# A change to a kernel

A Trainium2 kernel in Tile for eight cores. Each change is traced through the code before it is run; then its result is given, and at the end why.

## The inputs

From the reference program:

~~~python
kernel_name = 'mk_prb_d1_jaxref_r8_b3f696'
~~~

The reference program's inputs, by name, type and shape, before any split over the cores:

~~~text
L0_attn_hidden_states: bfloat16 [16, 512, 128]
L0_attn_Wq: bfloat16 [128, 256]
L0_attn_Wk: bfloat16 [128, 256]
L0_attn_Wv: bfloat16 [128, 128]
L0_attn_Wo: bfloat16 [128, 128]
L0_ffn_gate_w: bfloat16 [8, 128]
L0_ffn_lb_bias: bfloat16 [8]
L0_ffn_expert_gate_w: bfloat16 [8, 64, 128]
L0_ffn_expert_up_w: bfloat16 [8, 64, 128]
L0_ffn_expert_down_w: bfloat16 [8, 128, 64]
L0_ffn_shared_gate_w: bfloat16 [128, 128]
L0_ffn_shared_up_w: bfloat16 [128, 128]
L0_ffn_shared_down_w: bfloat16 [128, 128]
~~~

## The kernel

This version passes the check below.

~~~python
from contextlib import ExitStack
import concourse.bass as bass
import concourse.tile as tile
from concourse import mybir
from concourse.libnrt import PhysicalAddress
from concourse.replica_groups import get_dma_mask_from_physical, logical_to_physical_core_id
F32 = mybir.dt.float32
BF = mybir.dt.bfloat16
AF = mybir.ActivationFunctionType
ALU = mybir.AluOpType
AX = mybir.AxisListType
GROUPS = [list(range(8))]
BIG = 1.0e30
def input_shard_spec():
    return {"L0_attn_hidden_states": (("core_a", "core_b", "hbm"), None, None)}
def kernel(tc, ins, outs):
    nc = tc.nc
    x = ins["L0_attn_hidden_states"]
    out = outs[0]
    with ExitStack() as st:
        cp = st.enter_context(tc.tile_pool(name="const", bufs=1))
        wp = st.enter_context(tc.tile_pool(name="work", bufs=2))
        pp = st.enter_context(tc.tile_pool(name="probs", bufs=3))
        ps = st.enter_context(tc.tile_pool(name="psum", bufs=1, space=bass.MemoryType.PSUM))
        st.enter_context(tc.manual_schedule())
        vec, act = nc.vector.tensor_copy, nc.scalar.copy
        def accbank(dt=F32):
            return ps.tile([128, 512 if dt == F32 else 1024], dt, name="acc", tag="acc", bufs=1)
        banks = [ps.tile([128, 512], F32, name=f"bk{k}") for k in range(7)]
        held = []
        def ms(dt=F32, hold=False):
            k = banks.pop(0)
            (held if hold else banks).append(k)
            return k[:] if dt == F32 else k[:].bitcast(BF)
        def unhold():
            banks.append(held.pop(0))
        xs = cp.tile([128, 2, 4, 128], BF, name="xs")
        xv = x.rearrange("b (p i) d -> p b i d", i=4)
        wq = cp.tile([128, 256], BF, name="wq")
        wk = cp.tile([128, 256], BF, name="wk")
        wv = cp.tile([128, 128], BF, name="wv")
        wo = cp.tile([128, 128], BF, name="wo")
        gw = cp.tile([8, 128], BF, name="gw")
        lb = cp.tile([128, 8], BF, name="lb")
        wgn = cp.tile([128, 5, 128], BF, name="wgn")
        wun = cp.tile([128, 5, 128], BF, name="wun")
        wdn = cp.tile([128, 5, 128], BF, name="wdn")
        nc.sync.dma_start(out=xs[:, 0], in_=xv[:, 0])
        nc.scalar.dma_start(out=wk[:], in_=ins["L0_attn_Wk"][:, :])
        nc.sync.dma_start(out=xs[:, 1], in_=xv[:, 1])
        nc.scalar.dma_start(out=wq[:], in_=ins["L0_attn_Wq"][:, :])
        nc.sync.dma_start(out=wv[:], in_=ins["L0_attn_Wv"][:, :])
        kpad = cp.tile([128, 2, 2, 8, 2, 64], BF, name="kpad")
        zt = cp.tile([128, 1024], BF, name="zt")
        def kzero(hf):
            nc.sync.dma_start(out=kpad[:, hf].rearrange("k p j c t -> k p (j c t)"), in_=zt[:].unsqueeze(1).broadcast_to([128, 2, 1024]))
        nc.sync.dma_start(out=gw[:], in_=ins["L0_ffn_gate_w"][:, :])
        nc.sync.dma_start(out=lb[:], in_=ins["L0_ffn_lb_bias"].rearrange("(o e) -> o e", o=1).broadcast_to([128, 8]))
        for t, a, g in ((wgn, "L0_ffn_expert_gate_w", "L0_ffn_shared_gate_w"), (wun, "L0_ffn_expert_up_w", "L0_ffn_shared_up_w")):
            nc.sync.dma_start(out=t[:, 4, :], in_=ins[g][:, :])
            nc.sync.dma_start(out=t[:, 0:4, :], in_=ins[a].rearrange("(c e) i h -> (e i) c h", e=2))
        def late_loads():
            kzero(1)
            nc.sync.dma_start(out=wdn[:, 0:4, :].rearrange("h c (e i) -> h (c e) i", e=2), in_=ins["L0_ffn_expert_down_w"].rearrange("e h i -> h e i"))
            nc.sync.dma_start(out=wdn[:, 4, :], in_=ins["L0_ffn_shared_down_w"][:, :])
            nc.sync.dma_start(out=wo[:], in_=ins["L0_attn_Wo"][:, :])
        ident = cp.tile([128, 128], BF, name="ident")
        md = cp.tile([128, 768], BF, name="md")
        c16 = cp.tile([128, 3, 128], BF, name="c16")
        onesf = cp.tile([128, 1], F32, name="onesf")
        sts = cp.tile([128, 16], F32, name="sts")
        onesb = cp.tile([128, 128], BF, name="onesb")
        vs = [cp.tile([128, 3, 8, 18], BF, name=f"vs{b}") for b in range(2)]
        cm = cp.tile([128, 2], F32, name="cm")
        emat = cp.tile([128, 4, 128], BF, name="emat")
        selT = cp.tile([128, 1024], BF, name="selT")
        vb = [cp.tile([128, 8, 8, 18], BF, name=f"vb{b}") for b in range(2)]
        pds = [cp.tile([128, 2, 8, 128], BF, name=f"pd{k}") for k in range(3)]
        mhalf = cp.tile([128, 4], F32, name="mhalf")
        ve = cp.tile([128, 8], F32, name="ve")
        half = cp.tile([1, 2, 128], F32, name="half")
        nc.vector.memset(md[:], 1.0)
        nc.gpsimd.memset(ident[:], 1.0)
        nc.gpsimd.affine_select(out=ident[:], in_=ident[:], pattern=[[-1, 128]], compare_op=ALU.is_equal, fill=0.0, base=0, channel_multiplier=1)
        for c in range(2):
            nc.vector.tensor_reduce(out=cm[:, c:c + 1], in_=ident[:].rearrange("k (p c f) -> k p c f", c=2, f=16)[:, :, c, :], axis=AX.XY, op=ALU.add)
        nc.vector.memset(vb[0][:], 0.0)
        for c in range(2):
            nc.vector.memset(vb[0][64 * c:64 * c + 64, :, :, 9 * c + 8], 1.0)
        nc.gpsimd.memset(zt[:].bitcast(F32), 0.0)
        for lo, w in ((0, 128), (512, 64)):
            for c in range(2):
                sl = md[64 * c:64 * c + 64, lo:lo + 4 * w].rearrange("p (k s) -> p k s", k=4)
                nc.gpsimd.affine_select(out=sl, in_=sl, pattern=[[0, 4], [1, w]], compare_op=ALU.is_ge, fill=0.0, base=0, channel_multiplier=-1)
        nc.gpsimd.memset(mhalf[:], -0.5)
        nc.gpsimd.memset(c16[:, 0, :], 16.0)
        nc.gpsimd.memset(c16[:, 2, 0:64], 0.0)
        nc.gpsimd.tensor_scalar(c16[:, 1, :], md[:, 0:128], 16.0, None, ALU.mult)
        nc.gpsimd.tensor_scalar(c16[:, 2, 64:128], md[:, 512:576], 16.0, None, ALU.mult)
        for k in range(3):
            nc.gpsimd.memset(pds[k][:, :, 4:8, 0:64], 0.0)
        def late_consts():
            nc.gpsimd.memset(vb[1][:].bitcast(F32), 0.0)
            for c in range(2):
                nc.gpsimd.memset(vb[1][64 * c:64 * c + 64, :, :, 9 * c + 8], 1.0)
        def mk_emat():
            act(emat[:].rearrange("k c (e f) -> k c e f", e=2), ident[:, 0:8].rearrange("k (c e) -> k c e", e=2).unsqueeze(3).broadcast_to([128, 4, 2, 64]))
        def late_consts2():
            nc.gpsimd.memset(selT[:].bitcast(F32), 0.0)
            nc.gpsimd.memset(onesf[:], 1.0)
            nc.gpsimd.memset(half[:], 0.0)
            nc.gpsimd.memset(half[:, 0, 0:64], 1.0)
            nc.gpsimd.memset(half[:, 1, 64:128], 1.0)
        nc.gpsimd.memset(onesb[:], 1.0)
        kzero(0)
        st6 = cp.tile([128, 8, 6], F32, name="st6")
        mv = cp.tile([128, 8, 2], F32, name="mv")
        rstd = cp.tile([128, 8], F32, name="rstd")
        nmr = cp.tile([128, 8], F32, name="nmr")
        xn = cp.tile([128, 8, 128], BF, name="xn")
        xnT = cp.tile([128, 1024], BF, name="xnT")
        xT = cp.tile([128, 1024], BF, name="xT")
        qT = cp.tile([128, 2, 1024], BF, name="qT")
        kT = cp.tile([128, 2, 2, 8, 2, 64], BF, name="kT")
        def kspread(b, ch):
            for pl in range(4):
                rows = slice(32 * pl, 32 * pl + 32)
                nc.sync.dma_start(out=kpad[rows, ch, pl % 2], in_=kT[rows, ch, b])
        sd = cp.tile([128, 4], F32, name="sd")
        epst = cp.tile([128, 1], F32, name="epst")
        nc.vector.memset(epst[:], 1e-5)
        nc.scalar.preload_act_table(AF.Sqrt)
        def stats(b):
            for i in range(4 * b, 4 * b + 4):
                nc.vector.bn_stats(out=st6[:, i, :], in_=xs[:, b, i % 4, :])
            for i in range(4 * b, 4 * b + 4):
                nc.vector.bn_aggr(out=mv[:, i, :], in_=st6[:, i, :])
            bs = slice(4 * b, 4 * b + 4)
            if b == 0:
                mk_emat()
                nc.scalar.activation(sd[:], mv[:, bs, 1], AF.Sqrt, bias=epst[:], scale=1.0)
                nc.scalar.preload_act_table(AF.Silu)
                nc.vector.reciprocal(rstd[:, bs], sd[:])
            else:
                nc.gpsimd.tensor_scalar(ve[:, bs], mv[:, bs, 1], 1e-5, None, ALU.add)
                nc.gpsimd.tensor_tensor(rstd[:, bs], ve[:, bs], mhalf[:], ALU.pow)
        def norm(b):
            bs = slice(4 * b, 4 * b + 4)
            for i in range(4 * b, 4 * b + 4):
                (nc.gpsimd if b else nc.vector).tensor_scalar(xn[:, i, :], xs[:, b, i % 4, :], mv[:, i, 0:1], rstd[:, i:i + 1], ALU.subtract, ALU.mult)
            if b == 0:
                nc.vector.scalar_tensor_tensor(nmr[:, bs], mv[:, bs, 0], -1.0, rstd[:, bs], ALU.mult, ALU.mult)
            else:
                nc.gpsimd.tensor_tensor(nmr[:, bs], mv[:, bs, 0], rstd[:, bs], ALU.mult)
                nc.gpsimd.tensor_scalar(nmr[:, bs], nmr[:, bs], -1.0, None, ALU.mult)
        def xnt(b):
            tp = ms(BF)
            for i in range(4):
                nc.tensor.transpose(tp[:, 128 * i:128 * i + 128], xn[:, 4 * b + i, :], ident[:])
            act(xnT[:, 512 * b:512 * b + 512].rearrange("k (p i) -> k p i", i=4), tp[:, 0:512].rearrange("k (i p) -> k p i", i=4))
        def kproj(b, ch):
            ts = slice(512 * b, 512 * b + 512)
            kp = [ms(), ms()]
            for k in kp:
                nc.tensor.matmul(k[:], wk[:, 128 * ch:128 * ch + 128], xnT[:, ts], start=True, stop=True)
            kv = [k[:].rearrange("k (j t) -> k j t", j=8) for k in kp]
            nc.vector.tensor_scalar(kT[:, ch, b, :, 0, :], kv[0], cm[:, 0:1], None, ALU.mult)
            nc.scalar.activation(kT[:, ch, b, :, 1, :], kv[1], AF.Copy, scale=cm[:, 1:2])
        def qproj(b, ch):
            t0 = 512 * b
            if b == ch == 0:
                for eng, lo in ((act, 0), (vec, 256)):
                    qp = ms()
                    nc.tensor.matmul(qp[:, 0:256], wq[:, 0:128], xnT[:, lo:lo + 256], start=True, stop=True)
                    eng(qT[:, 0, lo:lo + 256], qp[:, 0:256])
                return
            qp = ms()
            nc.tensor.matmul(qp[:], wq[:, 128 * ch:128 * ch + 128], xnT[:, t0:t0 + 512], start=True, stop=True)
            act(qT[:, ch, t0:t0 + 512], qp[:])
        def vproj(b):
            wvv = wv[:].rearrange("k (p c d) -> k p c d", c=2, d=8)
            for c in range(2):
                vp = ms()[64 * c:64 * c + 64, :].rearrange("t (j n) -> t j n", j=8)
                for j in range(8):
                    nc.tensor.matmul(vp[:, j, :], xnT[:, 512 * b + 64 * j:512 * b + 64 * j + 64], wvv[:, :, c, :], start=True, stop=True)
                (act if c else vec)(vb[b][64 * c:64 * c + 64, :, :, 9 * c:9 * c + 8], vp.rearrange("t j (p d) -> t j p d", p=8))
        def vsum(b):
            for i in range(3):
                nc.gpsimd.tensor_tensor(vs[b][:, i], vb[b][:, 2 * i], vb[b][:, 2 * i + 1], ALU.add)
                if i:
                    nc.gpsimd.tensor_tensor(vs[b][:, i], vs[b][:, i], vs[b][:, i - 1], ALU.add)
        gwT = cp.tile([128, 8], BF, name="gwT")
        lg = cp.tile([128, 8, 8], F32, name="lg")
        t2 = cp.tile([128, 8, 8], F32, name="t2")
        gs = cp.tile([128, 8], F32, name="gs")
        mx = cp.tile([128, 8, 8], F32, name="mx")
        stt = cp.tile([128, 8, 16], F32, name="stt")
        sg = cp.tile([128, 8, 8], F32, name="sg")
        dn = cp.tile([128, 8], F32, name="dn")
        selm = cp.tile([128, 8, 8], BF, name="selm")
        mine = cp.tile([1, 16], F32, name="mine")
        every = cp.tile([1, 8, 16], F32, name="every")
        tot = cp.tile([1, 16], F32, name="tot")
        wm = cp.tile([1, 8], F32, name="wm")
        wmc = cp.tile([128, 4], F32, name="wmc")
        sel = stt[:, :, 8:16]
        def r_g():
            tg = ms(BF)
            nc.tensor.transpose(tg[:, 0:8], gw[:], ident[0:8, 0:8])
            nc.scalar.copy(gwT[:], tg[:, 0:8])
        def r_gs():
            gp = ms()
            nc.tensor.matmul(gp[:, 0:8], onesb[:], gwT[:], start=True, stop=True)
            nc.scalar.copy(gs[:], gp[:, 0:8])
            nc.gpsimd.tensor_tensor(t2[:], gs[:].unsqueeze(1).broadcast_to([128, 8, 8]), nmr[:].unsqueeze(2).broadcast_to([128, 8, 8]), ALU.mult)
            nc.gpsimd.tensor_tensor(t2[:], t2[:], lb[:].unsqueeze(1).broadcast_to([128, 8, 8]), ALU.add)
        def r_x():
            tp = ms(BF)
            for i in range(8):
                nc.tensor.transpose(tp[:, 128 * i:128 * i + 128], xs[:, i // 4, i % 4, :], ident[:])
            nc.vector.tensor_copy(xT[:], tp[:, 0:1024])
        def r_l():
            lp = ms()
            for i in range(8):
                nc.tensor.matmul(lp[:, 8 * i:8 * i + 8], xT[:, 128 * i:128 * i + 128], gwT[:], start=True, stop=True)
            nc.vector.tensor_tensor(lg[:], lp[:, 0:64].rearrange("t (i e) -> t i e", i=8), rstd[:].unsqueeze(2).broadcast_to([128, 8, 8]), ALU.mult)
            nc.gpsimd.tensor_tensor(lg[:], lg[:], t2[:], ALU.add)
        def r_3():
            nc.scalar.activation(sg[:], lg[:], AF.Tanh, scale=0.5)
            for i in range(8):
                nc.vector.max(out=mx[:, i, :], in_=lg[:, i, :])
            nc.vector.tensor_tensor(sel, lg[:], mx[:, :, 1:2].broadcast_to([128, 8, 8]), ALU.is_ge)
            nc.gpsimd.tensor_scalar(selm[:], sel, 1.0, BIG, ALU.subtract, ALU.mult)
            nc.gpsimd.tensor_scalar(sg[:], sg[:], 0.5, 0.5, ALU.mult, ALU.add)
            nc.gpsimd.tensor_tensor(sg[:], sg[:], sel, ALU.mult)
        def r_3b():
            nc.vector.tensor_reduce(out=dn[:], in_=sg[:], axis=AX.X, op=ALU.add)
            nc.vector.tensor_scalar(dn[:], dn[:], 1e-8, None, ALU.add)
            nc.vector.reciprocal(dn[:], dn[:])
            nc.gpsimd.tensor_tensor(stt[:, :, 0:8], sg[:], dn[:].unsqueeze(2).broadcast_to([128, 8, 8]), ALU.mult)
        def r_4(b):
            tsel = ms(BF)
            for i in range(4):
                nc.tensor.transpose(tsel[0:8, 128 * i:128 * i + 128], selm[:, 4 * b + i, :], ident[:])
            act(selT[0:8, 512 * b:512 * b + 512].rearrange("k (p i) -> k p i", i=4), tsel[0:8, 0:512].rearrange("k (i p) -> k p i", i=4))
        def r_5a():
            nc.vector.tensor_reduce(out=sts[:], in_=stt[:].rearrange("t i f -> t f i"), axis=AX.X, op=ALU.add)
        def r_5b():
            sp = ms()
            nc.tensor.matmul(sp[0:1, 0:16], onesf[:], sts[:], start=True, stop=True)
            nc.vector.tensor_copy(mine[:], sp[0:1, 0:16])
        def r_6a():
            nc.vector.tensor_reduce(out=tot[:], in_=every[:].rearrange("p r f -> p f r"), axis=AX.X, op=ALU.add)
            nc.vector.tensor_scalar(tot[:, 8:16], tot[:, 8:16], 1.0, None, ALU.max)
            nc.vector.reciprocal(tot[:, 8:16], tot[:, 8:16])
            nc.vector.tensor_tensor(wm[:], tot[:, 0:8], tot[:, 8:16], ALU.mult)
        def r_6b():
            wmp = ms()
            wmv = wm[:].rearrange("p (c e) -> p e c", e=2)
            for e in range(2):
                nc.tensor.matmul(wmp[:, 0:4], half[:, e, :], wmv[:, e, :], start=(e == 0), stop=(e == 1))
            nc.vector.tensor_copy(wmc[:], wmp[:, 0:4])
            nc.gpsimd.tensor_tensor(wds[:], wdT[:, 0:4, :], wmc[:].unsqueeze(2).broadcast_to([128, 4, 128]), ALU.mult)
        def bcast(k, dst, src):
            inc = cc.remote_dma_broadcast_einops(dst, src, remote_sem=cc.sems[k], repeat="R p f -> S p R f")
            cc.wait_inc(cc.sems[k], inc, acquire=[dst])
        wgT = cp.tile([128, 5, 128], BF, name="wgT")
        wuT = cp.tile([128, 5, 128], BF, name="wuT")
        wdT = cp.tile([128, 5, 128], BF, name="wdT")
        wds = cp.tile([128, 4, 128], BF, name="wds")
        hT = cp.tile([128, 5, 1024], BF, name="hT")
        def wtr(d, src, eng, al=None):
            tw = (al or ms)(BF)
            for c in range(5):
                nc.tensor.transpose(tw[:, 128 * c:128 * c + 128], src[:, c, :], ident[:])
            eng(d[:].rearrange("p c f -> p (c f)"), tw[:, 0:640])
        def ffn(b, c):
            ts = slice(512 * b, 512 * b + 512)
            g, u = ms()[:], ms()[:]
            nc.tensor.matmul(g, wgT[:, c, :], xnT[:, ts], start=True, stop=(c == 4))
            if c < 4:
                nc.tensor.matmul(g, emat[:, c, :], selT[:, ts], start=False, stop=True)
            nc.tensor.matmul(u, wuT[:, c, :], xnT[:, ts], start=True, stop=True)
            sl = wp.tile([128, 512], BF, name="sl")
            nc.scalar.activation(sl[:], g, AF.Silu)
            nc.vector.tensor_tensor(hT[:, c, ts], u, sl[:], ALU.mult)
        ob = [cp.tile([128, 512], BF, name=f"ob{b}") for b in range(2)]
        allb = [cp.tile([128, 8, 512], BF, name=f"allb{b}") for b in range(2)]
        ats = [cp.tile([128, 4, 128], BF, name=f"at{b}") for b in range(2)]
        prs = {}
        accs = {}
        def mm(o, m, z, j, a, e):
            b, hf, par = m // 4, m // 2 % 2, m % 2
            t0 = 512 * b
            if m < 1:
                rows = slice(64 * z + 32 * par, 64 * z + 32 * par + 32)
                k_ = kT[rows, hf, b, j]
            else:
                rows = slice(64 * z, 64 * z + 64)
                k_ = kpad[rows, hf, par, j]
            nc.tensor.matmul(o, k_.rearrange("k c t -> k (c t)"), qT[rows, hf, t0 + a:t0 + e], start=True, stop=True, skip_group_check=True)
        def rr(m, k):
            r = [ms()[:], ms()[:]]
            if k < 2:
                parts = ((0, 384, k, 128, 512), (384, 512, k + 4, 384, 512))
            else:
                parts = ((0, 256, 2, 256, 512), (256, 512, 3, 256, 512))
            for lo, hi, j, a, e in parts:
                for z in range(2):
                    mm(r[z][:, lo:hi], m, z, j, a, e)
            if k == 0:
                prs[m] = pp.tile([128, 3, 2, 512], BF, name="pr"), pds[m % 3]
            for z in range(2):
                nc.scalar.activation(prs[m][0][:, k, z], r[z], AF.Square, bias=4.0, scale=1.0)
        def diag(m):
            ev = [ms()[:], ms()[:]]
            for q in range(4):
                for z in range(2):
                    mm(ev[z][:, 128 * q:128 * q + 128], m, z, 2 * q, 128 * q, 128 * q + 128)
            for z in range(2):
                y = pp.tile([128, 4, 128], BF, name=f"y{z}")
                nc.vector.scalar_tensor_tensor(y[:].rearrange("p k s -> p (k s)"), ev[z], 4.0, md[:, 0:512], ALU.add, ALU.mult)
                eng = nc.vector if (m in (0, 1) and z == 0) or m == 7 else nc.gpsimd
                eng.tensor_tensor(pds[m % 3][:, z, 0:4, :], y[:], y[:], ALU.mult)
        def odd(m):
            od = [ms()[:, 0:256], ms()[:, 0:256]]
            for q in range(4):
                for z in range(2):
                    mm(od[z][:, 64 * q:64 * q + 64], m, z, 2 * q + 1, 128 * q + 64, 128 * q + 128)
            yo = pp.tile([128, 2, 256], BF, name="yo")
            for z in range(2):
                nc.vector.scalar_tensor_tensor(yo[:, z], od[z], 4.0, md[:, 512:768], ALU.add, ALU.mult)
            yv = yo[:].rearrange("p z (k s) -> p z k s", k=4)
            (nc.vector if m == 7 else nc.gpsimd).tensor_tensor(pds[m % 3][:, :, 4:8, 64:128], yv, yv, ALU.mult)
        def av(m, z):
            b, hf, par = m // 4, m // 2 % 2, m % 2
            pl = 2 * z + par
            if par == 0 and z == 0:
                acc = accs[b, hf] = accbank()[:, 0:288].rearrange("t (i p n) -> t i p n", i=4, p=4)
                first = True
                for i in range(4):
                    if b or hf:
                        terms = [(0, vs[b][:, i - 1])] if i else []
                    else:
                        terms = [(0, vb[b][:, j]) for j in range(2 * i)]
                    terms += [(1, vb[b][:, 2 * i]), (2, vb[b][:, 2 * i + 1])]
                    for k, v in terms:
                        nc.tensor.matmul(acc[:, i].rearrange("t p n -> t (p n)"), c16[:, k, :], v[:, 4 * hf:4 * hf + 4, :].rearrange("t p n -> t (p n)"), start=first, stop=False, skip_group_check=True)
                        first = False
            acc = accs[b, hf]
            pr, pd = prs[m]
            def blk(j, i):
                if j // 2 == i:
                    return pd[:, z, 4 * (j % 2) + j // 2, :]
                if j < 2:
                    return pr[:, j, z, 128 * (i - 1):128 * i]
                if j < 4:
                    return pr[:, 2, z, 256 * (j - 2) + 128 * (i - 2):256 * (j - 2) + 128 * (i - 1)]
                return pr[:, j - 4, z, 384:512]
            for i in range(4):
                for j in range(2 * i + 2):
                    nc.tensor.matmul(acc[:, i, pl, :], blk(j, i), vb[b][:, j, 4 * hf + pl, :], start=False, stop=(j == 2 * i + 1), skip_group_check=True)
            if par == 1 and z == 1:
                src = acc
                if m < 7:
                    src = wp.tile([128, 4, 4, 18], F32, name="accs")
                    act(src[:], acc)
                def normalize():
                    rc = wp.tile([128, 4, 8], F32, name="rc")
                    av_ = src[:].rearrange("t i p (c n) -> t i (p c) n", c=2)
                    nc.vector.tensor_scalar(rc[:], av_[:, :, :, 8], 32e-9, None, ALU.add)
                    nc.vector.reciprocal(rc[:], rc[:])
                    nc.vector.tensor_tensor(
                        ats[b][:, :, 64 * hf:64 * hf + 64].rearrange("t i (q d) -> t i q d", d=8), av_[:, :, :, 0:8],
                        rc[:].unsqueeze(3).broadcast_to([128, 4, 8, 8]), ALU.mult)
                later.append(normalize)
        later = []
        fin = {}
        def fin_t(b):
            tp = ms(BF)
            for i in range(4):
                nc.tensor.transpose(tp[:, 128 * i:128 * i + 128], ats[b][:, i, :], ident[:])
            aT = fin[b, "a"] = wp.tile([128, 512], BF, name="aT")
            nc.vector.tensor_copy(aT[:], tp[:, 0:512])
        def fin_d(b, cs=(4, 0, 1, 2, 3)):
            first = (b, "o") not in fin
            if first:
                fin[b, "o"] = ms(hold=True)
            op = fin[b, "o"]
            for c in cs:
                w = wds[:, c, :] if c < 4 else wdT[:, 4, :]
                for i in range(4):
                    nc.tensor.matmul(op[:, 128 * i:128 * i + 128], hT[:, c, 512 * b + i:512 * b + 512:4], w, start=first, stop=False, skip_group_check=True)
                    first = False
        def fin_o(b):
            op, aT = fin[b, "o"], fin[b, "a"]
            for i in range(4):
                nc.tensor.matmul(op[:, 128 * i:128 * i + 128], aT[:, i:512:4], wo[:], start=False, stop=True, skip_group_check=True)
            nc.vector.tensor_tensor(ob[b][:], op[:], xs[:, b].rearrange("p i d -> p (i d)"), ALU.add)
            unhold()
        def ship(b):
            ov = out.rearrange("(r b) (p i) d -> p b r (i d)", b=2, i=4)[:, b]
            for arm in tc.SwitchCoreId([mybir.EngineType.Pool, mybir.EngineType.SP], n=128):
                rank = arm.logical % 8
                home = logical_to_physical_core_id(arm.logical - rank, arm.node_id_4)
                if rank:
                    dst = PhysicalAddress.from_phys(home, node_id=arm.node_id_4)
                    cc.remote_dma(allb[b][:, rank, :], ob[b][:], remote_sem=cc.sems[1 + b], pid=dst.pnc, routing_id=dst.rid, dma_engine_mask=get_dma_mask_from_physical(arm.pa.phys, home))
                else:
                    total = sum(bin(get_dma_mask_from_physical(logical_to_physical_core_id(arm.logical + r, arm.node_id_4), home)).count("1") for r in range(1, 8))
                    nc.sync.dma_start(out=ov[:, 0], in_=ob[b][:])
                    cc.wait_inc(cc.sems[1 + b], total, acquire=[allb[b][:]])
                    nc.sync.dma_start(out=ov[:, 1:8], in_=allb[b][:, 1:8])
        cc = st.enter_context(tc.collective(replica_groups=GROUPS, shared_outs=[every[:], allb[0][:], allb[1][:]], sems=3))
        wu = accbank()
        for _ in range(36):
            nc.tensor.matmul(wu[:, 0:128], ident[:], ident[:], start=True, stop=True)
        def warm(k):
            for _ in range(k):
                nc.tensor.matmul(wu[:], ident[:], xs[:, 0].rearrange("p i d -> p (i d)"), start=True, stop=True)
        stats(0)
        norm(0)
        stats(1)
        xnt(0)
        warm(3)
        kproj(0, 0)
        qproj(0, 0)
        warm(3)
        kspread(0, 0)
        late_loads()
        r_g()
        norm(1)
        fill = {
            0: ([lambda: vproj(0), lambda: warm(1)], [r_gs, r_x, late_consts], [lambda: kproj(0, 1), lambda: kspread(0, 1), lambda: warm(1)], []),
            1: ([lambda: qproj(0, 1), lambda: xnt(1)], [r_l, late_consts2], [r_3, lambda: wtr(wuT, wun, vec)], [lambda: wtr(wgT, wgn, act)]),
            2: ([lambda: kproj(1, 0), lambda: kspread(1, 0), lambda: qproj(1, 0)], [lambda: vsum(0)], [r_3b, lambda: ffn(0, 4)], []),
            3: ([lambda: r_4(0), lambda: vproj(1)], [r_5a], [lambda: ffn(0, 0)], [lambda: wtr(wdT, wdn, vec), r_5b]),
            4: ([lambda: ffn(0, 1)], [lambda: bcast(0, every[:], mine[:]), lambda: vsum(1)], [lambda: ffn(0, 2)], [lambda: r_4(1)]),
            5: ([lambda: kproj(1, 1), lambda: kspread(1, 1), lambda: qproj(1, 1)], [r_6a], [lambda: ffn(0, 3)], []),
            6: ([lambda: ffn(1, 4)], [r_6b], [lambda: ffn(1, 0)], [lambda: fin_t(0)]),
            7: ([lambda: ffn(1, 1)], [lambda: fin_d(0), lambda: fin_o(0)], [lambda: ffn(1, 2)], [lambda: ship(0), lambda: ffn(1, 3)]),
        }
        for m in range(8):
            f1, mid, f2, end = fill[m]
            rr(m, 0)
            diag(m)
            for g in f1:
                g()
            rr(m, 1)
            while later:
                later.pop()()
            for g in mid:
                g()
            if m:
                av(m - 1, 0)
            odd(m)
            rr(m, 2)
            for g in f2:
                g()
            if m:
                av(m - 1, 1)
            for g in end:
                g()
        fin_d(1)
        av(7, 0)
        av(7, 1)
        later.pop()()
        fin_t(1)
        fin_o(1)
        ship(1)
~~~

## The check

Each version is built for the chip and then run in the instruction-level simulator with its race detector on. The run must end, and the outputs must be finite and agree with the reference within bounds. A version can fail by a data race, a semaphore race, a deadlock, NaN or inf, wrong values, a read of memory that it has not written, or a refusal by the build. The simulator fills memory that was never written with NaN and refuses most reads of bytes that still belong to an earlier tile. Tile gives a tile its slot at its first write; tiles of one tag take their slots in the order in which the code first writes them, while other ready work may be reordered; a deadlock over slots is found when the kernel is built.

## Change 1, to the kernel above

~~~diff
--- before.py
+++ after.py
@@ -50,10 +50,10 @@
         nc.sync.dma_start(out=xs[:, 1], in_=xv[:, 1])
         nc.scalar.dma_start(out=wq[:], in_=ins["L0_attn_Wq"][:, :])
         nc.sync.dma_start(out=wv[:], in_=ins["L0_attn_Wv"][:, :])
-        kpad = cp.tile([128, 2, 2, 8, 2, 64], BF, name="kpad")
+        kpad = cp.tile([128, 2, 2, 2, 512], BF, name="kpad")
         zt = cp.tile([128, 1024], BF, name="zt")
         def kzero(hf):
-            nc.sync.dma_start(out=kpad[:, hf].rearrange("k p j c t -> k p (j c t)"), in_=zt[:].unsqueeze(1).broadcast_to([128, 2, 1024]))
+            nc.sync.dma_start(out=kpad[:, hf].rearrange("k p c t -> k p (c t)"), in_=zt[:].unsqueeze(1).broadcast_to([128, 2, 1024]))
         nc.sync.dma_start(out=gw[:], in_=ins["L0_ffn_gate_w"][:, :])
         nc.sync.dma_start(out=lb[:], in_=ins["L0_ffn_lb_bias"].rearrange("(o e) -> o e", o=1).broadcast_to([128, 8]))
         for t, a, g in ((wgn, "L0_ffn_expert_gate_w", "L0_ffn_shared_gate_w"), (wun, "L0_ffn_expert_up_w", "L0_ffn_shared_up_w")):
@@ -121,11 +121,19 @@
         xnT = cp.tile([128, 1024], BF, name="xnT")
         xT = cp.tile([128, 1024], BF, name="xT")
         qT = cp.tile([128, 2, 1024], BF, name="qT")
-        kT = cp.tile([128, 2, 2, 8, 2, 64], BF, name="kT")
+        kT = cp.tile([128, 2, 2, 512], BF, name="kT")
+        kM = cp.tile([128, 2, 512], BF, name="kM")
         def kspread(b, ch):
-            for pl in range(4):
-                rows = slice(32 * pl, 32 * pl + 32)
-                nc.sync.dma_start(out=kpad[rows, ch, pl % 2], in_=kT[rows, ch, b])
+            if b == ch == 0:
+                for pl in (1, 3):
+                    rows = slice(32 * pl, 32 * pl + 32)
+                    nc.sync.dma_start(out=kpad[rows, 0, 1], in_=kM[rows])
+                return
+            for par in range(2):
+                for z in range(2):
+                    for c in range(2):
+                        r = 64 * z + 32 * par + 16 * c
+                        nc.sync.dma_start(out=kpad[r:r + 16, ch, par, c], in_=kT[r:r + 16, ch, b])
         sd = cp.tile([128, 4], F32, name="sd")
         epst = cp.tile([128, 1], F32, name="epst")
         nc.vector.memset(epst[:], 1e-5)
@@ -158,15 +166,17 @@
             for i in range(4):
                 nc.tensor.transpose(tp[:, 128 * i:128 * i + 128], xn[:, 4 * b + i, :], ident[:])
             act(xnT[:, 512 * b:512 * b + 512].rearrange("k (p i) -> k p i", i=4), tp[:, 0:512].rearrange("k (i p) -> k p i", i=4))
-        def kproj(b, ch):
+        def kproj(b, ch, eng):
             ts = slice(512 * b, 512 * b + 512)
-            kp = [ms(), ms()]
+            kp = [ms() for _ in range(1 if b or ch else 2)]
             for k in kp:
                 nc.tensor.matmul(k[:], wk[:, 128 * ch:128 * ch + 128], xnT[:, ts], start=True, stop=True)
-            kv = [k[:].rearrange("k (j t) -> k j t", j=8) for k in kp]
-            nc.vector.tensor_scalar(kT[:, ch, b, :, 0, :], kv[0], cm[:, 0:1], None, ALU.mult)
-            nc.scalar.activation(kT[:, ch, b, :, 1, :], kv[1], AF.Copy, scale=cm[:, 1:2])
-        def qproj(b, ch):
+            if b or ch:
+                eng(kT[:, ch, b], kp[0])
+            else:
+                nc.vector.tensor_scalar(kM[:, 0], kp[0], cm[:, 0:1], None, ALU.mult)
+                nc.scalar.activation(kM[:, 1], kp[1], AF.Copy, scale=cm[:, 1:2])
+        def qproj(b, ch, eng_=act):
             t0 = 512 * b
             if b == ch == 0:
                 for eng, lo in ((act, 0), (vec, 256)):
@@ -176,7 +186,7 @@
                 return
             qp = ms()
             nc.tensor.matmul(qp[:], wq[:, 128 * ch:128 * ch + 128], xnT[:, t0:t0 + 512], start=True, stop=True)
-            act(qT[:, ch, t0:t0 + 512], qp[:])
+            eng_(qT[:, ch, t0:t0 + 512], qp[:])
         def vproj(b):
             wvv = wv[:].rearrange("k (p c d) -> k p c d", c=2, d=8)
             for c in range(2):
@@ -184,11 +194,17 @@
                 for j in range(8):
                     nc.tensor.matmul(vp[:, j, :], xnT[:, 512 * b + 64 * j:512 * b + 64 * j + 64], wvv[:, :, c, :], start=True, stop=True)
                 (act if c else vec)(vb[b][64 * c:64 * c + 64, :, :, 9 * c:9 * c + 8], vp.rearrange("t j (p d) -> t j p d", p=8))
+        drips = []
+        def drip(n=1):
+            for _ in range(min(n, len(drips))):
+                drips.pop(0)()
+        def flush():
+            drip(len(drips))
         def vsum(b):
-            for i in range(3):
-                nc.gpsimd.tensor_tensor(vs[b][:, i], vb[b][:, 2 * i], vb[b][:, 2 * i + 1], ALU.add)
-                if i:
-                    nc.gpsimd.tensor_tensor(vs[b][:, i], vs[b][:, i], vs[b][:, i - 1], ALU.add)
+            vp = vb[b][:, 0:6].rearrange("k (i o) p n -> k i o (p n)", o=2)
+            drips.append(lambda: nc.vector.tensor_tensor(vs[b][:].rearrange("k i p n -> k i (p n)"), vp[:, :, 0], vp[:, :, 1], ALU.add))
+            for i in (1, 2):
+                drips.append(lambda i=i: nc.vector.tensor_tensor(vs[b][:, i], vs[b][:, i], vs[b][:, i - 1], ALU.add))
         gwT = cp.tile([128, 8], BF, name="gwT")
         lg = cp.tile([128, 8, 8], F32, name="lg")
         t2 = cp.tile([128, 8, 8], F32, name="t2")
@@ -228,15 +244,19 @@
         def r_3():
             nc.scalar.activation(sg[:], lg[:], AF.Tanh, scale=0.5)
             for i in range(8):
-                nc.vector.max(out=mx[:, i, :], in_=lg[:, i, :])
-            nc.vector.tensor_tensor(sel, lg[:], mx[:, :, 1:2].broadcast_to([128, 8, 8]), ALU.is_ge)
+                drips.append(lambda i=i: nc.vector.max(out=mx[:, i, :], in_=lg[:, i, :]))
+            drips.append(lambda: nc.vector.tensor_tensor(sel, lg[:], mx[:, :, 1:2].broadcast_to([128, 8, 8]), ALU.is_ge))
+        def r_3p():
+            flush()
             nc.gpsimd.tensor_scalar(selm[:], sel, 1.0, BIG, ALU.subtract, ALU.mult)
             nc.gpsimd.tensor_scalar(sg[:], sg[:], 0.5, 0.5, ALU.mult, ALU.add)
             nc.gpsimd.tensor_tensor(sg[:], sg[:], sel, ALU.mult)
         def r_3b():
-            nc.vector.tensor_reduce(out=dn[:], in_=sg[:], axis=AX.X, op=ALU.add)
-            nc.vector.tensor_scalar(dn[:], dn[:], 1e-8, None, ALU.add)
-            nc.vector.reciprocal(dn[:], dn[:])
+            drips.append(lambda: nc.vector.tensor_reduce(out=dn[:], in_=sg[:], axis=AX.X, op=ALU.add))
+            drips.append(lambda: nc.vector.tensor_scalar(dn[:], dn[:], 1e-8, None, ALU.add))
+            drips.append(lambda: nc.vector.reciprocal(dn[:], dn[:]))
+        def r_3c():
+            flush()
             nc.gpsimd.tensor_tensor(stt[:, :, 0:8], sg[:], dn[:].unsqueeze(2).broadcast_to([128, 8, 8]), ALU.mult)
         def r_4(b):
             tsel = ms(BF)
@@ -250,10 +270,10 @@
             nc.tensor.matmul(sp[0:1, 0:16], onesf[:], sts[:], start=True, stop=True)
             nc.vector.tensor_copy(mine[:], sp[0:1, 0:16])
         def r_6a():
-            nc.vector.tensor_reduce(out=tot[:], in_=every[:].rearrange("p r f -> p f r"), axis=AX.X, op=ALU.add)
-            nc.vector.tensor_scalar(tot[:, 8:16], tot[:, 8:16], 1.0, None, ALU.max)
-            nc.vector.reciprocal(tot[:, 8:16], tot[:, 8:16])
-            nc.vector.tensor_tensor(wm[:], tot[:, 0:8], tot[:, 8:16], ALU.mult)
+            drips.append(lambda: nc.vector.tensor_reduce(out=tot[:], in_=every[:].rearrange("p r f -> p f r"), axis=AX.X, op=ALU.add))
+            drips.append(lambda: nc.vector.tensor_scalar(tot[:, 8:16], tot[:, 8:16], 1.0, None, ALU.max))
+            drips.append(lambda: nc.vector.reciprocal(tot[:, 8:16], tot[:, 8:16]))
+            drips.append(lambda: nc.vector.tensor_tensor(wm[:], tot[:, 0:8], tot[:, 8:16], ALU.mult))
         def r_6b():
             wmp = ms()
             wmv = wm[:].rearrange("p (c e) -> p e c", e=2)
@@ -283,6 +303,7 @@
             nc.tensor.matmul(u, wuT[:, c, :], xnT[:, ts], start=True, stop=True)
             sl = wp.tile([128, 512], BF, name="sl")
             nc.scalar.activation(sl[:], g, AF.Silu)
+            drip(1)
             nc.vector.tensor_tensor(hT[:, c, ts], u, sl[:], ALU.mult)
         ob = [cp.tile([128, 512], BF, name=f"ob{b}") for b in range(2)]
         allb = [cp.tile([128, 8, 512], BF, name=f"allb{b}") for b in range(2)]
@@ -294,11 +315,11 @@
             t0 = 512 * b
             if m < 1:
                 rows = slice(64 * z + 32 * par, 64 * z + 32 * par + 32)
-                k_ = kT[rows, hf, b, j]
+                k_ = kM[rows, :, 64 * j:64 * j + 64]
             else:
                 rows = slice(64 * z, 64 * z + 64)
-                k_ = kpad[rows, hf, par, j]
-            nc.tensor.matmul(o, k_.rearrange("k c t -> k (c t)"), qT[rows, hf, t0 + a:t0 + e], start=True, stop=True, skip_group_check=True)
+                k_ = kpad[rows, hf, par, :, 64 * j:64 * j + 64]
+            nc.tensor.matmul(o, k_, qT[rows, hf, t0 + a:t0 + e], start=True, stop=True, skip_group_check=True)
         def rr(m, k):
             r = [ms()[:], ms()[:]]
             if k < 2:
@@ -321,6 +342,7 @@
                 y = pp.tile([128, 4, 128], BF, name=f"y{z}")
                 nc.vector.scalar_tensor_tensor(y[:].rearrange("p k s -> p (k s)"), ev[z], 4.0, md[:, 0:512], ALU.add, ALU.mult)
                 eng = nc.vector if (m in (0, 1) and z == 0) or m == 7 else nc.gpsimd
+                drip(1)
                 eng.tensor_tensor(pds[m % 3][:, z, 0:4, :], y[:], y[:], ALU.mult)
         def odd(m):
             od = [ms()[:, 0:256], ms()[:, 0:256]]
@@ -330,6 +352,7 @@
             yo = pp.tile([128, 2, 256], BF, name="yo")
             for z in range(2):
                 nc.vector.scalar_tensor_tensor(yo[:, z], od[z], 4.0, md[:, 512:768], ALU.add, ALU.mult)
+                drip(3 if m == 1 else 1)
             yv = yo[:].rearrange("p z (k s) -> p z k s", k=4)
             (nc.vector if m == 7 else nc.gpsimd).tensor_tensor(pds[m % 3][:, :, 4:8, 64:128], yv, yv, ALU.mult)
         def av(m, z):
@@ -368,15 +391,16 @@
                 def normalize():
                     rc = wp.tile([128, 4, 8], F32, name="rc")
                     av_ = src[:].rearrange("t i p (c n) -> t i (p c) n", c=2)
-                    nc.vector.tensor_scalar(rc[:], av_[:, :, :, 8], 32e-9, None, ALU.add)
-                    nc.vector.reciprocal(rc[:], rc[:])
-                    nc.vector.tensor_tensor(
+                    drips.append(lambda: nc.vector.tensor_scalar(rc[:], av_[:, :, :, 8], 32e-9, None, ALU.add))
+                    drips.append(lambda: nc.vector.reciprocal(rc[:], rc[:]))
+                    drips.append(lambda: nc.vector.tensor_tensor(
                         ats[b][:, :, 64 * hf:64 * hf + 64].rearrange("t i (q d) -> t i q d", d=8), av_[:, :, :, 0:8],
-                        rc[:].unsqueeze(3).broadcast_to([128, 4, 8, 8]), ALU.mult)
+                        rc[:].unsqueeze(3).broadcast_to([128, 4, 8, 8]), ALU.mult))
                 later.append(normalize)
         later = []
         fin = {}
         def fin_t(b):
+            flush()
             tp = ms(BF)
             for i in range(4):
                 nc.tensor.transpose(tp[:, 128 * i:128 * i + 128], ats[b][:, i, :], ident[:])
@@ -423,7 +447,7 @@
         stats(1)
         xnt(0)
         warm(3)
-        kproj(0, 0)
+        kproj(0, 0, None)
         qproj(0, 0)
         warm(3)
         kspread(0, 0)
@@ -431,13 +455,13 @@
         r_g()
         norm(1)
         fill = {
-            0: ([lambda: vproj(0), lambda: warm(1)], [r_gs, r_x, late_consts], [lambda: kproj(0, 1), lambda: kspread(0, 1), lambda: warm(1)], []),
-            1: ([lambda: qproj(0, 1), lambda: xnt(1)], [r_l, late_consts2], [r_3, lambda: wtr(wuT, wun, vec)], [lambda: wtr(wgT, wgn, act)]),
-            2: ([lambda: kproj(1, 0), lambda: kspread(1, 0), lambda: qproj(1, 0)], [lambda: vsum(0)], [r_3b, lambda: ffn(0, 4)], []),
-            3: ([lambda: r_4(0), lambda: vproj(1)], [r_5a], [lambda: ffn(0, 0)], [lambda: wtr(wdT, wdn, vec), r_5b]),
+            0: ([lambda: vproj(0), lambda: warm(1)], [r_gs, r_x, late_consts], [lambda: kproj(0, 1, vec), lambda: kspread(0, 1), lambda: warm(1)], [lambda: qproj(0, 1)]),
+            1: ([lambda: xnt(1)], [r_l, late_consts2, r_3], [lambda: wtr(wuT, wun, vec)], [lambda: wtr(wgT, wgn, act), r_3p]),
+            2: ([lambda: kproj(1, 0, vec), lambda: kspread(1, 0), lambda: qproj(1, 0)], [r_3b], [lambda: vsum(0), lambda: ffn(0, 4)], [r_3c]),
+            3: ([lambda: r_4(0), lambda: vproj(1)], [flush, r_5a], [lambda: ffn(0, 0)], [lambda: wtr(wdT, wdn, vec), r_5b]),
             4: ([lambda: ffn(0, 1)], [lambda: bcast(0, every[:], mine[:]), lambda: vsum(1)], [lambda: ffn(0, 2)], [lambda: r_4(1)]),
-            5: ([lambda: kproj(1, 1), lambda: kspread(1, 1), lambda: qproj(1, 1)], [r_6a], [lambda: ffn(0, 3)], []),
-            6: ([lambda: ffn(1, 4)], [r_6b], [lambda: ffn(1, 0)], [lambda: fin_t(0)]),
+            5: ([lambda: kproj(1, 1, vec), lambda: kspread(1, 1), lambda: qproj(1, 1)], [r_6a], [lambda: ffn(0, 3)], []),
+            6: ([lambda: ffn(1, 4)], [flush, r_6b], [lambda: ffn(1, 0)], [lambda: fin_t(0)]),
             7: ([lambda: ffn(1, 1)], [lambda: fin_d(0), lambda: fin_o(0)], [lambda: ffn(1, 2)], [lambda: ship(0), lambda: ffn(1, 3)]),
         }
         for m in range(8):
@@ -465,6 +489,7 @@
         av(7, 0)
         av(7, 1)
         later.pop()()
+        flush()
         fin_t(1)
         fin_o(1)
         ship(1)
~~~

### Trace

1. The diff, in order.
- `kpad` becomes `[128, 2, 2, 2, 512]` (hf, par, c, token), and `kzero` flattens it as `(c t)`.
- `kT` becomes `[128, 2, 2, 512]`, and `kM` `[128, 2, 512]` is new (2 KiB per partition).
- `kspread` has two branches: two 32-row copies from `kM`, or eight 16-row copies from `kT`.
- `kproj` takes an engine and one PSUM bank, or two for (0,0). `qproj` gets an engine argument.
- `drips`, `drip` and `flush` are new. `vsum` moves from Pool to Vector and is queued.
- `r_3`, `r_3b`, `r_6a` and `normalize` queue their Vector work; `r_3p` and `r_3c` are new.
- `mm` passes a 3-D stationary operand.
- `ffn`, `diag` and `odd` call `drip`; `fin_t`, the tail and some `fill` lists flush.

2. `kpad` zeroing. `kpad[:, hf]` is [128, 2, 2, 512], flattened to [128, 2, 1024], which matches the `zt` broadcast. Every byte of each half is zeroed before any spread, since `kzero(0)` comes before `kspread(0, 0)` and `late_loads` before `kspread(0, 1)`.

3. Do the unmasked 16-row copies give the old masked values? `cm[:, c]` sums ident over `(p c f)` with f=16, so it is 1 where (k//16)%2 == c. The copy uses `r = 64 * z + 32 * par + 16 * c` and writes `kpad[r:r + 16, ch, par, c]`. For z=1, par=1, c=1, r=112 and 112//16=7 is odd, so c=1. The first trip has r=0 and c=0. Each row thus lands in its own c half, and the other half must hold zero. For ch=1 that zero comes from `kzero(1)`.

4. What of ch=0, where b=0 first copies all of `kM` into par 1? `kM[:, 0]` is scaled by `cm[:, 0:1]` and `kM[:, 1]` by `cm[:, 1:2]`, so the foreign half is a finite value times 0. Then `kspread(1, 0)` overwrites only the own halves and zeros remain in the others. Rows outside a par's 32-row band keep the zeros of `kzero`. The layout therefore stays block-masked for b=1.

5. Who writes what is read? m=0 reads `kM[rows, :, 64 * j:64 * j + 64]`, both halves written in `kproj(0, 0, None)`. m=1 reads par 1 of hf 0, filled from rows 32..63 and 96..127 of `kM`. m=2 and 3 read hf 1 from `kspread(0, 1)`; m=4 and 5 read hf 0 from `kspread(1, 0)`, issued in m=2 after all of m=1's reads; m=6 and 7 read hf 1 from `kspread(1, 1)`, issued in m=5 after m=3. `kT[:, 0, 0]` is never written, and no line reads it because the (0,0) branch returns. These tile accesses are tracked, so the copies wait for the earlier matmuls.

6. Is the new stationary operand legal? `kM[rows, :, 64j:64j+64]` is [32, 2, 64] with element steps 512 and 1: 128 columns, with partitions from dim 0 alone, as the Trainium skill's SBUF page requires. It cannot be flattened, since 512 is not 64, so the matmul sees two free dims. The output has 128 partitions in (c, t) order, as before. Moving operands with two free dims occur in `wvv[:, :, c, :]`; the stationary side is new in that form. The skill describes an operand as a start address with step/count pairs, which the pattern fits. A builder shape test is the only open point.

7. `kproj` elsewhere: `eng(kT[:, ch, b], kp[0])` is [128, 512] from [128, 512], a Vector read of PSUM into bf16 SBUF. One bank fewer is taken, and no view from `ms` lives across seven rotations.

8. Queue, m=1. `r_3` in mid pushes eight `max` and one `is_ge`, 9 in all. `odd(1)` drips 3 twice, leaving 3. `r_3p` at the end flushes `max` 6, `max` 7 and `is_ge`, then Pool reads `sel`. `lg` was completed in `r_l` before the pushes, and `i=i` binds each index.

9. m=2. `r_3b` pushes 3; `odd(2)` pops two; `vsum(0)` appends 3, giving 4; `ffn(0, 4)` pops the reciprocal. `r_3c` flushes the `vs[0]` work and then reads `dn`. The first reader of `vs[0]` is `av(2, 0)` in m=3 (hf=1). The view `vp[:, :, 0]` is [128, 3, 144], equal to the flattened `vs`, and the two later adds form the same prefix sums in the same order.

10. m=3 and 4. `normalize` of m=1 pushes 3 and mid's `flush` issues them. In m=4 `vsum(1)` pushes 3; `odd(4)` pops two and `ffn(0, 2)` one. `av(4, 0)` in m=5 is the first reader of `vs[1]`. `vproj(1)` wrote `vb[1]` in m=3.

11. m=5 and 6. `normalize` pushes 3, `r_6a` 4, so 7. `odd(5)` leaves 5, `ffn(0, 3)` 4, `diag(6)` 2, `ffn(1, 4)` 1, and mid's flush 0 before `r_6b` reads `wm`. `every` is read after the `acquire` in `bcast`. `fin_t(0)` in m=6 then finds both halves of `ats[0]` written.

12. m=7 and the tail. `normalize` of m=5 pushes 3; `odd(7)` pops two and `ffn(1, 2)` the last, so nothing enters `ship(0)`. After `av(7, 1)`, `later.pop()()` pushes 3, and `flush()` issues them before `fin_t(1)`.

13. Can delayed writes to `rc` or reads of `accs` close a slot cycle? Both have two slots in `wp`. The m=1 `accs` tile is last read in m=3, before the m=3 tile is written in m=4; the m=3 tile finishes in m=5, before m=6. `rc` tiles are first written in the same order as their calls. For m=7 `src` is the acc bank itself, with no later `accbank`. The queue only moves instructions later, always before their readers, so dependences still point backwards.

14. Neighbours on Vector: a drip between `y` and its square, or between `od` parts, touches none of those tiles. The moved `qproj(0, 1)` at the end of m=0 precedes `rr(2, 0)`, its first reader of `qT[:, 1]`, and `xnT` for b=0 is ready.

15. Weighing. Layout, masks and every drained queue hold in the printed order. The riskiest new access is the 3-D stationary read of `kpad`, closed for values by the zero halves of steps 2 to 4 and for form by step 6, with a small doubt left on the builder. The forecast is a pass; a build refusal is the next possibility.

Verdict before the run: it passes the check (chance of passing: 86 in 100).

### Result

The version was refused by the build.

~~~text
AssertionError: matmul: the stationary operand (lhsT) lowers to [[1024, 32], [512, 2], [1, 64]], which must be a [K, M] pattern with exactly one free dimension (got 3 dims including the partition dim); slice or rearrange lhsT so its free dims merge (the compiler back end: "RHS AP can only have one free dimension")
~~~

## Trying a fix

The whole message concerns one stationary operand. Its step 1024 and count 32 are the row of `kM` (2 x 512) and a 32-row band, so the line is `k_ = kM[rows, :, 64 * j:64 * j + 64]` in `mm` at m=0. The pairs [512, 2] and [1, 64] are c and t. They merge only if c steps 64, but the change made it step 512 and dropped the flattening. The `kpad` branch for m of 1 and above has the same slip. A repair can put the two 64-element halves of each j side by side. Storing `kpad` and `kM` as (j, c, t) supplies that and leaves the unmasked `kT`, the single bank and the 16-row copies of the change. Their writers must then place c between j and t.

~~~diff
--- before.py
+++ after.py
@@ -51,8 +51,8 @@
         nc.scalar.dma_start(out=wq[:], in_=ins["L0_attn_Wq"][:, :])
         nc.sync.dma_start(out=wv[:], in_=ins["L0_attn_Wv"][:, :])
-        kpad = cp.tile([128, 2, 2, 2, 512], BF, name="kpad")
+        kpad = cp.tile([128, 2, 2, 8, 2, 64], BF, name="kpad")
         zt = cp.tile([128, 1024], BF, name="zt")
         def kzero(hf):
-            nc.sync.dma_start(out=kpad[:, hf].rearrange("k p c t -> k p (c t)"), in_=zt[:].unsqueeze(1).broadcast_to([128, 2, 1024]))
+            nc.sync.dma_start(out=kpad[:, hf].rearrange("k p j c t -> k p (j c t)"), in_=zt[:].unsqueeze(1).broadcast_to([128, 2, 1024]))
         nc.sync.dma_start(out=gw[:], in_=ins["L0_ffn_gate_w"][:, :])
         nc.sync.dma_start(out=lb[:], in_=ins["L0_ffn_lb_bias"].rearrange("(o e) -> o e", o=1).broadcast_to([128, 8]))
@@ -123,5 +123,5 @@
         qT = cp.tile([128, 2, 1024], BF, name="qT")
         kT = cp.tile([128, 2, 2, 512], BF, name="kT")
-        kM = cp.tile([128, 2, 512], BF, name="kM")
+        kM = cp.tile([128, 8, 2, 64], BF, name="kM")
         def kspread(b, ch):
             if b == ch == 0:
@@ -134,5 +134,5 @@
                     for c in range(2):
                         r = 64 * z + 32 * par + 16 * c
-                        nc.sync.dma_start(out=kpad[r:r + 16, ch, par, c], in_=kT[r:r + 16, ch, b])
+                        nc.sync.dma_start(out=kpad[r:r + 16, ch, par, :, c, :], in_=kT[r:r + 16, ch, b].rearrange("k (j t) -> k j t", j=8))
         sd = cp.tile([128, 4], F32, name="sd")
         epst = cp.tile([128, 1], F32, name="epst")
@@ -175,6 +175,7 @@
                 eng(kT[:, ch, b], kp[0])
             else:
-                nc.vector.tensor_scalar(kM[:, 0], kp[0], cm[:, 0:1], None, ALU.mult)
-                nc.scalar.activation(kM[:, 1], kp[1], AF.Copy, scale=cm[:, 1:2])
+                kv = [k[:].rearrange("k (j t) -> k j t", j=8) for k in kp]
+                nc.vector.tensor_scalar(kM[:, :, 0, :], kv[0], cm[:, 0:1], None, ALU.mult)
+                nc.scalar.activation(kM[:, :, 1, :], kv[1], AF.Copy, scale=cm[:, 1:2])
         def qproj(b, ch, eng_=act):
             t0 = 512 * b
@@ -316,9 +317,9 @@
             if m < 1:
                 rows = slice(64 * z + 32 * par, 64 * z + 32 * par + 32)
-                k_ = kM[rows, :, 64 * j:64 * j + 64]
+                k_ = kM[rows, j]
             else:
                 rows = slice(64 * z, 64 * z + 64)
-                k_ = kpad[rows, hf, par, :, 64 * j:64 * j + 64]
-            nc.tensor.matmul(o, k_, qT[rows, hf, t0 + a:t0 + e], start=True, stop=True, skip_group_check=True)
+                k_ = kpad[rows, hf, par, j]
+            nc.tensor.matmul(o, k_.rearrange("k c t -> k (c t)"), qT[rows, hf, t0 + a:t0 + e], start=True, stop=True, skip_group_check=True)
         def rr(m, k):
             r = [ms()[:], ms()[:]]
~~~

Both branches of `mm` now give 128 contiguous columns, one free dimension, in the old (c, t) order. Tile sizes are unchanged. The 16-row copies write eight runs of 64 elements, and the zero halves stay as before, so the values should hold. The new risk is the shape of those copies, [16, 8, 64] on both sides, and a later fault in the queued Vector work that the refusal hid; the recount of its flushes finds none. Chance of passing: 87 in 100.

The patched version passed the check.

The run confirms that `[32, 128]` and `[64, 128]` stationary slices with one free dimension build and that values and queues pass, though the patched version was not run on a chip. The patch cures the fault for the check and adds no order. It gives up the c-outermost layout: each row of a 16-row copy is now eight 64-element runs in place of one of 512. The queues, `kT` and the engine choices stay. No hunk was tested alone.

## Why change 1 failed

The deciding rule is the one that the build states for a matmul: the stationary operand is [K, M], with partitions and a single free dimension. Two dims such as c and t here count as one only where the outer step equals the inner step times the inner count. Before the change the (j, c, t) order of `kT` and `kpad` met this for any fixed j, and `k_.rearrange("k c t -> k (c t)")` wrote the merge out.

On a chip. The build refuses this version, so no program exists and nothing reaches a chip.

The trace in hindsight. Step 6 went wrong. It derived the steps correctly, said "It cannot be flattened, since 512 is not 64, so the matmul sees two free dims", and then excused this with `wvv[:, :, c, :]`. That slice is the moving operand in `vproj`, so it shows nothing about the stationary side. The general operand description in the skill was likewise taken as permission, though a looser general form does not exclude a tighter rule for lhsT. Step 15 repeated the closure and left only "a small doubt" on the builder.

The printed diff pointed to the fault: the original `mm` flattened its stationary slice, and change 1 deleted exactly that call, because the new strides made it impossible. Every other stationary operand printed, such as `wk[:, 128 * ch:128 * ch + 128]` or the stepped `hT[:, c, 512 * b + i:512 * b + 512:4]`, has one free dim.

The row masks of step 3 and the queue counts of steps 8, 9 and 11 hold against the code, and the patched version keeps both. In step 4 the words "all of `kM`" are too wide: the two copies take both c halves, but only of rows 32 to 63 and 96 to 127, as step 5 says.

To carry over. When a layout change alters a matmul's stationary operand, write out its step and count pairs and check that the free dims merge into one; a multi-dim moving operand is no evidence for lhsT.
